# A change to a kernel

A Trainium2 kernel in raw Bass. Each change is traced through the code before it is run; then its result is given, and at the end why.

## The kernel

This version passes the check below. Parts that the changes do not touch are left out, as marked.

~~~python
from contextlib import ExitStack
import concourse.bass as bass
from concourse import mybir
F32 = mybir.dt.float32
F32R = mybir.dt.float32r
BF16 = mybir.dt.bfloat16
I32 = mybir.dt.int32
ALU = mybir.AluOpType
ACT = mybir.ActivationFunctionType
AX_X = mybir.AxisListType.X
P = 128
UNROLL = 4
class Tile:
    def __init__(self, loop, offset):
        self.loop, self.offset = loop, offset
        self.slot = offset % UNROLL
        self.half = offset % 2
    def times(self, size, add=0):
        if isinstance(self.loop, int):
            return self.offset * size + add
        return self.loop * (UNROLL * size) + (self.offset * size + add)
    def turn(self, size):
        whole = (self.offset // UNROLL + 1) * size
        return whole if isinstance(self.loop, int) else self.loop * size + whole
    def has(self, back):
        return not isinstance(self.loop, int) or self.offset >= back
class Count:
    def __init__(self, sem, per=1):
        self.sem, self.per, self.base = sem, per, 0
    def upto(self, tile, back=0):
        return tile.times(self.per, self.base + self.per * (1 - back))
    def all(self, n):
        return self.base + self.per * n
    def close(self, n):
        self.base += self.per * n
class Slots:
    def __init__(self, sems):
        self.sems, self.bases = sems, [0] * UNROLL
    def sem(self, tile):
        return self.sems[tile.slot]
    def landed(self, tile, back=0):
# ... lines 42 to 44 left out
    def close(self, n):
        self.bases = [v for _, v in self.used(n)]
def in_steps(eng, n, stages):
    deepest = max(lag for lag, _ in stages)
    first = -(-(deepest + UNROLL) // UNROLL)
    last = n // UNROLL
    def straight(steps):
        for s in steps:
            for lag, stage in stages:
                if 0 <= s - lag < n:
                    stage(Tile(0, s - lag))
    if last - first < 2:
        straight(range(n + deepest))
        return
    straight(range(first * UNROLL))
    with eng.Fori(first, last) as i:
        for j in range(UNROLL):
            for lag, stage in stages:
                stage(Tile(i, j - lag))
    straight(range(last * UNROLL, n + deepest))
def build(nc, x, src, dst, edge_weight, w_self0, b_self0, w_neigh0, b_neigh0, gamma, beta,
          w_self1, b_self1, w_neigh1, b_neigh1, w_neigh2, w_qkv, out):
    N, D = x.shape
    E = src.shape[0]
    DC = D // P
    NT = -(-N // P)
    NREST = N - (NT - 1) * P
    PAIRS = N // (2 * P)
    PAIR_REST = N - PAIRS * 2 * P
    ET = -(-E // P)
# ... lines 75 to 78 left out
    PAD_NODE = NT * P - 1
# ... lines 80 to 83 left out
    assert ER * ET == E and ER <= P and PAD_NODE >= N and D == DC * P and NT <= P and NT * P < 32768
# ... lines 85 to 89 left out
    values = [nc.dram_tensor(f"values{i}", [N, D], F32, kind="Internal").ap() for i in range(3)]
    ctx = ExitStack()
    with ctx:
        def sb(name, shape, dt, where=ctx):
            return where.enter_context(nc.sbuf_tensor(name, shape, dt))
        def pb(name, shape, dt, where):
            return where.enter_context(nc.psum_tensor(name, shape, dt))
        def sem(name):
            return ctx.enter_context(nc.semaphore(name))
# ... lines 99 to 107 left out
        node_idx = sb("node_idx", [P, NT], I32)
        var_term = sb("var_term", [P, 3], F32)
        mean_factor = sb("mean_factor", [P, 1], F32)
        last_scale = sb("last_scale", [P, NT], F32)
        same_run = sb("same_run", [P, EP], BF16)
        w_hi = [sb(f"w_hi{k}", [P, DC, D], F32R) for k in range(3)]
        w_lo = [sb(f"w_lo{k}", [P, DC, D], F32R) for k in range(3)]
        pool_steps = sem("pool_steps")
        rows_in = sem("rows_in")
# ... lines 117 to 140 stand in the diff
            src_all_i = sb("src_all_i", [P, E], I32, ph)
            src_all = sb("src_all", [P, EP], F32, ph)
            rec = sb("rec", [P, ET, 4], F32, ph)
            hi_i = sb("hi_i", [P, ET], I32, ph)
# ... lines 145 to 161 left out
            base = sb("base", [P, P], F32, ph)
# ... lines 163 to 204 left out
            scattered = slots("scattered")
            guard_out = sem("guard_out")
            back_in = sem("back_in")
            rows_ready = sem("rows_ready")
# ... lines 209 to 215 stand in the diff
                sp.wait_ge(edge_clear, 1)
                sp.dma_start(edge_ints[0:ER, 0, :], src.rearrange("(p t) -> p t", t=ET)).then_inc(edges_in, 16)
# ... lines 218 to 224 stand in the diff
                sp.wait_ge(guard_out, 32)
                for s, v in scattered.used(ET):
                    sp.wait_ge(s, v)
                for t in range(0, ET, 8):
# ... lines 229 to 231 left out
                sp.dma_start(same_run_row.rearrange("o (t l) -> (o t) l", l=P), same_t[:]).then_inc(rows_out, 16)
                sp.dma_start(sorted_src_row[:, 1:EP + 1].rearrange("o (t l) -> (o t) l", l=P), src_t[:])\
                    .then_inc(rows_out, 16)
                sp.dma_start(sorted_src_row[:, 0:1], guard[:, 0:1]).then_inc(rows_out, 16)
                sp.wait_ge(rows_out, 48)
                sp.dma_start(same_run[:], same_run_row[0, :].partition_broadcast(P)).then_inc(rows_in, 16)
            @block.gpsimd
            def _(pool):
                nc.gpsimd.iota(iota_i[:], [[1, P]], base=0, channel_multiplier=0).then_inc(iotas, 1)
                nc.gpsimd.iota(iota_part_i[:], [[0, 1]], base=0, channel_multiplier=1).then_inc(iotas, 1)
# ... lines 242 to 246 left out
                    pool.sem_inc(pool_steps, 1)
                    nc.gpsimd.indirect_dma_start(
                        records, bass.IndirectOffsetOnAxis(ap=cur_rank[:, t.slot:t.slot + 1], axis=0),
                        cur_rec[:, t.slot, :], None).then_inc(scattered.sem(t), 16)
# ... lines 251 to 257 stand in the diff
                        act.wait_ge(looked.sem, looked.upto(t, 2))
                    nc.scalar.activation(hot_hi_t[:, t.half, :], p_hot[t.half][:], ACT.Copy).then_inc(hot_copied.sem, 1)
                def copy_rec(t):
                    act.wait_ge(ranked.sem, ranked.upto(t))
                    if t.has(UNROLL):
                        act.wait_ge(scattered.sem(t), scattered.landed(t, 1))
                    nc.scalar.activation(cur_rec[:, t.slot, :].unsqueeze(1), rec[:, bass.ds(t.times(1), 1), :],
                                         ACT.Copy).then_inc(rec_copied.sem, 1)
                in_steps(act, ET, [(0, copy_hot), (3, copy_rec)])
            @block.vector
            def _(dve):
# ... lines 269 to 280 left out
                for k, (_, term) in enumerate(NESTED_VARIANCE):
# ... lines 282 to 309 left out
                in_steps(dve, ET, [(0, one_hot), (2, add_hist)])
                total = hist[:, ET * P:(ET + 1) * P]
                dve.wait_ge(hist_sum.sem, hist_sum.all(ET))
# ... lines 313 to 323 left out
                link(nc.vector.scalar_tensor_tensor(base[:], prefix[:], row_offset[:, 0:1], total, ALU.add, ALU.subtract))
                def make_table(t):
                    if t.has(2):
                        dve.wait_ge(looked.sem, looked.upto(t, 2))
                    nc.vector.tensor_tensor(table[:, t.half, 0:P], base[:], hist[:, bass.ds(t.times(P), P)],
# ... lines 329 to 343 left out
                def sum_rank(t):
                    column = bass.ds(t.times(1), 1)
                    dve.wait_ge(ranked.sem, ranked.upto(t))
                    if t.has(UNROLL):
                        dve.wait_ge(scattered.sem(t), scattered.landed(t, 1))
                    nc.vector.tensor_tensor(cur_rank[:, t.slot:t.slot + 1], rank_a[:, column], rank_b[:, column], ALU.add)\
                        .then_inc(rank_summed.sem, 1)
                dve.wait_ge(src_all_done, 1)
# ... lines 352 to 358 stand in the diff
                nc.vector.tensor_copy(src_t[:], back[:, 1:P + 1, 0]).then_inc(rows_ready, 1)
                for f in range(3):
                    last = nc.vector.tensor_copy(col_t[:, f, :], back[:, 1:P + 1, f + 1])
# ... lines 362 to 374 left out
            def _(pe):
# ... lines 376 to 382 left out
                in_steps(pe, ET, [(0, histogram)])
# ... lines 384 to 400 left out
                in_steps(pe, ET, [(0, turn), (1, look)])
# ... lines 402 to 404 left out
                for f, rows in enumerate((src_t[:], col_t[:, 0, :], col_t[:, 1, :], col_t[:, 2, :], last_t[:])):
# ... lines 406 to 418 left out
        product_done = Count(sem("product_done"))
# ... lines 420 to 434 left out
        class Norm:
            def __init__(self, name):
                self.mean = Count(sem(f"{name}_mean"))
                self.squares = Count(sem(f"{name}_squares"))
                self.std = Count(sem(f"{name}_std"))
                self.rstd = Count(sem(f"{name}_rstd"))
                self.scale = Count(sem(f"{name}_scale"))
                self.applied = Count(sem(f"{name}_applied"))
            def close(self, n, counts=None):
                for count in counts or (self.mean, self.squares, self.std, self.rstd, self.scale, self.applied):
                    count.close(n)
        norm_inner = Norm("inner")
# ... lines 447 to 452 left out
        def norm_steps(norm, y, y_ready, stats, junk, target, target_free, width=1):
            def column(t, k, w=1):
                return stats[:, t.slot, k:k + w]
            def mean(eng, t):
                eng.wait_ge(y_ready.sem, y_ready.upto(t))
                eng.tensor_tensor(column(t, NEG_MEAN), column(t, SUM), mean_factor[:], ALU.mult)\
                    .then_inc(norm.mean.sem, 1)
            def squares(act, t):
                act.wait_ge(norm.mean.sem, norm.mean.upto(t))
                nc.scalar.activation(junk[:, t.half, :], y[:, t.slot, :], ACT.Square, bias=column(t, NEG_MEAN),
                                     accum_out=column(t, SQUARES)).then_inc(norm.squares.sem, 1)
            def std(act, t):
                act.wait_ge(norm.squares.sem, norm.squares.upto(t))
                for k, (factor, _) in enumerate(NESTED_VARIANCE[:width]):
                    last = nc.scalar.activation(column(t, STD + k), column(t, SQUARES), ACT.Sqrt,
                                                bias=var_term[:, k:k + 1], scale=factor / D)
                last.then_inc(norm.std.sem, 1)
            def rstd(dve, t):
                dve.wait_ge(norm.std.sem, norm.std.upto(t))
                nc.vector.reciprocal(column(t, RSTD, width), column(t, STD, width)).then_inc(norm.rstd.sem, 1)
            def shift(eng, t):
                eng.wait_ge(norm.rstd.sem, norm.rstd.upto(t))
                if width == 1:
                    shifted = eng.tensor_tensor(column(t, SHIFT), column(t, RSTD), column(t, NEG_MEAN), ALU.mult)
                else:
                    shifted = eng.tensor_scalar(column(t, SHIFT, width), column(t, RSTD, width), column(t, NEG_MEAN),
                                                None, ALU.mult)
                shifted.then_inc(norm.scale.sem, 1)
            def apply(act, t):
                act.wait_ge(norm.scale.sem, norm.scale.upto(t))
                target_free(act, t)
                nc.scalar.activation(target(t), y[:, t.slot, :], ACT.Identity, bias=column(t, SHIFT),
                                     scale=column(t, RSTD)).then_inc(norm.applied.sem, 1)
            steps = dict(mean=mean, squares=squares, std=std, rstd=rstd, shift=shift, apply=apply)
            return lambda name, eng: lambda t: steps[name](eng, t)
# ... lines 488 to 493 left out
        def gather_rows(to, x_dram, cur, t, landed):
            nc.gpsimd.indirect_dma_start(to[:, t.slot, :], None, x_dram,
                                         bass.IndirectOffsetOnAxis(ap=cur[:, t.slot:t.slot + 1], axis=0))\
                .then_inc(landed.sem(t), 16)
        def scatter_steps(norm, cur, done, y_dram):
            def pick_last(t):
                if t.has(UNROLL):
                    nc.gpsimd.wait_ge(rows_scattered.sem(t), rows_scattered.landed(t, 1))
                pick_index(nc.gpsimd, t, last_picked, cur, last_idx)
            def scatter(t):
                nc.gpsimd.wait_ge(norm.applied.sem, norm.applied.upto(t))
                index_ready(nc.gpsimd, t, last_picked)
                nc.gpsimd.indirect_dma_start(
                    y_dram, bass.IndirectOffsetOnAxis(ap=cur[:, t.slot:t.slot + 1], axis=0),
                    done[:, t.slot, :], None, bounds_check=N - 1, oob_is_err=False).then_inc(rows_scattered.sem(t), 16)
            return pick_last, scatter
        def split_product(bank, hi, lo, slot, w_cols=slice(None)):
            for c in range(DC):
                for a, w in ((hi, w_hi), (hi, w_lo), (lo, w_hi)):
                    last = nc.tensor.matmul(bank, a[:, c, :], w[slot][:, c, w_cols],
# ... lines 514 to 520 stand in the diff
                cur = sb(f"cur_e{layer}", [P, UNROLL], I32, ph)
                hi = sb(f"edge_hi{layer}", [P, UNROLL, DC, P], F32R, ph)
                lo = sb(f"edge_lo{layer}", [P, UNROLL, DC, P], F32R, ph)
                rows = sb(f"rows{layer}", [P, UNROLL, D], F32, ph)
                bias_in = sb(f"bias_in_e{layer}", [P, 2, D], F32, ph)
                bias = sb(f"bias_e{layer}", [P, D], F32, ph)
                turned_bank = [pb(f"pt_e{layer}{k}", [P, DC, P], F32, ph) for k in range(2)]
                sums = sb(f"sums{layer}", [P, UNROLL, DC, P], F32, ph)
                product_bank = [pb(f"pp_e{layer}{k}", [P, D], F32, ph) for k in range(2)]
                if to_nodes:
                    own = sb(f"own{layer}", [P, UNROLL, D], F32, ph)
                    cur_own = sb(f"cur_own{layer}", [P, UNROLL], I32, ph)
                    cur_last = sb(f"cur_last{layer}", [P, UNROLL], I32, ph)
                    y = sb(f"y{layer}", [P, UNROLL, D], F32, ph)
                    junk = sb(f"junk_e{layer}", [P, 2, D], F32, ph)
                    stats = sb(f"stats{layer}", [P, UNROLL, STATS], F32, ph)
                    def rows_free(act, t):
                        if t.has(UNROLL):
# ... lines 539 to 551 stand in the diff
                        sp.dma_start(neigh_rows[EP:EP + 1, :], fill).then_inc(fill_stored.sem, 16)
                    def store(t):
                        sp.wait_ge(rows_done.sem, rows_done.upto(t))
                        sp.dma_start(neigh_rows[bass.ds(t.times(P), P), :], rows[:, t.slot, :])\
                            .then_inc(rows_stored.sem(t), 16)
                    if not to_nodes:
                        in_steps(sp, ET, [(0, store)])
                    for s, v in (rows_scattered if to_nodes else rows_stored).used(ET):
                        sp.wait_ge(s, v)
                    if biases:
                        sp.wait_ge(fill_stored.sem, fill_stored.all(1))
                @block.gpsimd
                def _(pool):
# ... lines 565 to 568 left out
                    def gather(t):
                        index_ready(pool, t, index_picked)
                        gather_rows(e, x_dram, cur, t, gathered)
# ... lines 572 to 575 left out
                    def gather_own(t):
                        index_ready(pool, t, own_picked)
                        gather_rows(own, x_dram, cur_own, t, gathered2)
                    if to_nodes:
                        in_steps(pool, ET, [(0, pick_neighbour), (4, pick_own), (10, pick_last),
                                            (0, gather), (4, gather_own), (10, scatter)])
                    else:
                        in_steps(pool, ET, [(0, pick_neighbour), (0, gather)])
                @block.scalar
                def _(act):
                    def weigh(t):
                        act.wait_ge(gathered.sem(t), gathered.landed(t))
                        nc.scalar.activation(e[:, t.slot, :], e[:, t.slot, :], ACT.Copy,
                                             scale=weight_at[:, bass.ds(t.times(1), 1)]).then_inc(scaled.sem, 1)
                    def high(t):
                        act.wait_ge(summed.sem, summed.upto(t))
# ... lines 592 to 605 stand in the diff
                        dve.wait_ge(consts_in.sem, consts_in.all(len(biases)))
                        nc.vector.tensor_tensor(bias[:], bias_in[:, 0, :], bias_in[:, 1, :], ALU.add)\
                            .then_inc(consts_made.sem, 1)
                    if layer == 0:
                        dve.wait_ge(rows_in, 16)
                    def run_sums(t):
# ... lines 612 to 617 left out
                        for c in range(DC):
# ... lines 619 to 623 left out
                    def low(t):
                        dve.wait_ge(high_done.sem, high_done.upto(t))
                        if t.has(UNROLL):
                            dve.wait_ge(product_done.sem, product_done.upto(t, UNROLL))
                        nc.vector.tensor_tensor(lo[:, t.slot], sums[:, t.slot], hi[:, t.slot].bitcast(F32),
                                                ALU.subtract).then_inc(low_done.sem, 1)
                    def rows_out(t):
                        dve.wait_ge(product_done.sem, product_done.upto(t))
                        if t.has(UNROLL):
                            dve.wait_ge(rows_stored.sem(t), rows_stored.landed(t, 1))
                        if not t.has(1):
                            dve.wait_ge(consts_made.sem, consts_made.all(1))
# ... lines 636 to 638 left out
                    def residual(t):
                        dve.wait_ge(product_done.sem, product_done.upto(t))
                        dve.wait_ge(gathered2.sem(t), gathered2.landed(t))
                        if t.has(UNROLL):
                            dve.wait_ge(norm_outer.applied.sem, norm_outer.applied.upto(t, UNROLL))
                        nc.vector.scalar_tensor_tensor(
                            y[:, t.slot, :], product_bank[t.half][:], 1.0, own[:, t.slot, :], ALU.mult, ALU.add,
# ... lines 646 to 655 stand in the diff
                        if by_weight:
                            pe.wait_ge(scaled.sem, scaled.upto(t))
                        else:
                            pe.wait_ge(gathered.sem(t), gathered.landed(t))
                        if t.has(2):
                            pe.wait_ge(summed.sem, summed.upto(t, 2))
                        for c in range(DC):
# ... lines 663 to 665 left out
                    def product(t):
# ... lines 667 to 670 left out
                        split_product(product_bank[t.half][:], hi[:, t.slot], lo[:, t.slot], slot)\
                            .then_inc(product_done.sem, 1)
                    in_steps(pe, ET, [(0, turn), (3, product)])
            for count in (index_picked, turned, summed, high_done, low_done, product_done):
# ... lines 675 to 679 left out
            if biases:
                consts_in.close(len(biases))
# ... lines 682 to 690 left out
        def node_phase(layer, x_dram, y_drams, slot, jobs):
            inner = layer == 0
            nested = not inner
            with ExitStack() as ph:
                xs = sb(f"x{layer}", [P, UNROLL, D], F32, ph)
                g = sb(f"g{layer}", [P, UNROLL, D], F32, ph)
                cur = sb(f"cur_n{layer}", [P, UNROLL], I32, ph)
                hi = sb(f"x_hi{layer}", [P, 2, DC, P], F32R, ph)
                lo = sb(f"x_lo{layer}", [P, 2, DC, P], F32R, ph)
                y = sb(f"y{layer}", [P, UNROLL, D], F32, ph)
                done = [sb(f"done{layer}{k}", [P, UNROLL, D], F32, ph) for k in range(len(y_drams))]
                junk = sb(f"junk_n{layer}", [P, 2, D], F32, ph)
                stats = sb(f"stats{layer}", [P, UNROLL, STATS], F32, ph)
                gamma_beta = sb(f"gamma_beta{layer}", [P, 2, D], F32, ph)
                turned_bank = [pb(f"pt_n{layer}{k}", [P, DC, P], F32, ph) for k in range(2)]
                product_bank = [pb(f"pp_n{layer}{k}", [P, D], F32, ph) for k in range(2)]
                if inner:
                    xb = sb("xb", [P, UNROLL, D], F32, ph)
# ... lines 709 to 715 stand in the diff
                    if t.has(UNROLL):
                        act.wait_ge(rows_stored.sem(t), rows_stored.landed(t, 1))
                if inner:
                    norm1 = norm_steps(norm_inner, y, y_done, stats, junk, None, None)
# ... lines 720 to 725 left out
                def _(sp):
                    for k, b in enumerate(rows_in):
                        sp.dma_start(gamma_beta[:, k, :], b.partition_broadcast(P)).then_inc(consts_in.sem, 16)
                    def load(t):
                        if t.has(UNROLL):
                            sp.wait_ge(y_done.sem, y_done.upto(t, UNROLL))
                            if inner:
                                sp.wait_ge(x_plus_beta.sem, x_plus_beta.upto(t, UNROLL))
                        n = NREST if isinstance(t.loop, int) and t.offset == NT - 1 else P
                        sp.dma_start(xs[0:n, t.slot, :], x_dram[bass.ds(t.times(P), n), :])\
                            .then_inc(x_landed.sem(t), 16)
                    def store(t):
                        n = NREST if isinstance(t.loop, int) and t.offset == NT - 1 else P
                        for k, y_dram in enumerate(y_drams):
                            applied = (norm_outer.applied, applied_twice)[k]
# ... lines 741 to 750 stand in the diff
                @block.gpsimd
                def _(pool):
                    def fetch(t):
                        if t.has(UNROLL):
# ... lines 755 to 758 left out
                    def add_beta(t):
                        pool.wait_ge(x_landed.sem(t), x_landed.landed(t))
# ... lines 761 to 764 left out
                    def apply_twice(t):
                        pool.wait_ge(norm_outer.scale.sem, norm_outer.scale.upto(t))
                        if t.has(UNROLL):
                            pool.wait_ge(stored_twice.sem(t), stored_twice.landed(t, 1))
# ... lines 769 to 772 left out
                    if inner:
                        in_steps(pool, NT, [(0, fetch), (2, add_beta), (3, norm1("mean", pool)),
                                            (6, norm2("mean", pool)), (8, norm2("shift", pool))])
                    else:
                        in_steps(pool, NT, [(0, fetch), (5, apply_twice)])
                @block.scalar
                def _(act):
                    def high(t):
                        act.wait_ge(turned.sem, turned.upto(t))
                        if t.has(2):
                            act.wait_ge(product_done.sem, product_done.upto(t, 2))
                        nc.scalar.activation(hi[:, t.half], turned_bank[t.half][:], ACT.Copy)\
                            .then_inc(high_done.sem, 1)
                    if inner:
                        stages = [(9, norm2("apply", act)), (0, high), (4, norm1("squares", act)),
                                  (7, norm2("squares", act)), (4, norm1("std", act)), (7, norm2("std", act))]
# ... lines 789 to 796 stand in the diff
                        dve.wait_ge(consts_in.sem, consts_in.all(len(rows_in)))
                    def low(t):
                        dve.wait_ge(high_done.sem, high_done.upto(t))
                        if t.has(2):
                            dve.wait_ge(product_done.sem, product_done.upto(t, 2))
                        nc.vector.tensor_tensor(lo[:, t.half], turned_bank[t.half][:], hi[:, t.half].bitcast(F32),
                                                ALU.subtract).then_inc(low_done.sem, 1)
                    def preact(t):
                        dve.wait_ge(product_done.sem, product_done.upto(t))
                        dve.wait_ge(gathered.sem(t), gathered.landed(t))
                        nc.vector.tensor_tensor(product_bank[t.half][:], product_bank[t.half][:], g[:, t.slot, :],
                                                ALU.add).then_inc(preact_done.sem, 1)
                    def residual(t):
                        dve.wait_ge(preact_done.sem, preact_done.upto(t))
                        if t.has(UNROLL):
                            if inner:
# ... lines 813 to 820 left out
                    def center(t):
                        dve.wait_ge(norm_inner.mean.sem, norm_inner.mean.upto(t))
# ... lines 823 to 842 left out
                    if inner:
                        stages = [(8, norm2("rstd", dve)), (2, preact), (5, norm1("rstd", dve)), (0, low),
                                  (4, center), (2, residual), (5, outer)]
# ... lines 846 to 853 stand in the diff
                        pe.wait_ge(x_landed.sem(t), x_landed.landed(t))
                        if t.has(2):
                            pe.wait_ge(low_done.sem, low_done.upto(t, 2))
                        for c in range(DC):
# ... lines 858 to 860 left out
                    def product(t):
# ... lines 862 to 864 left out
                        split_product(product_bank[t.half][:], hi[:, t.half], lo[:, t.half], slot)\
                            .then_inc(product_done.sem, 1)
                    in_steps(pe, NT, [(0, turn), (1, product)])
            for count in (index_picked, turned, high_done, low_done, product_done, preact_done, y_done):
                count.close(NT)
            for ring in [gathered, x_landed] + stores:
                ring.close(NT)
            consts_in.close(len(rows_in))
            norm_outer.close(NT)
            if nested:
                for count in (applied_twice, ratio_done):
                    count.close(NT)
            if inner:
                for count in (norm_inner.mean, norm_inner.squares, norm_inner.std, norm_inner.rstd):
                    count.close(NT)
                for count in (x_plus_beta, scaled_gamma, y2_done):
                    count.close(NT)
        def attention(x_dram, y_dram):
            with ExitStack() as keep:
# ... lines 884 to 886 left out
                query_product(x_dram, y_dram, v_all, scores)
                softmax_terms(scores, exps)
                weighted_sums(v_all, exps, x_dram, y_dram)
        def query_product(x_dram, y_dram, v_all, scores):
            with ExitStack() as ph:
                e = [sb(f"e_{side}", [P, UNROLL, D], F32, ph) for side in ("src", "dst")]
                cur = [sb(f"cur_{side}", [P, UNROLL], I32, ph) for side in ("src", "dst")]
                hi = [sb(f"hi_{side}", [P, 2, DC, P], F32R, ph) for side in ("src", "dst")]
                lo = [sb(f"lo_{side}", [P, 2, DC, P], F32R, ph) for side in ("src", "dst")]
# ... lines 896 to 898 left out
                turned_bank = [pb(f"pt_{side}", [P, DC, P], F32, ph) for side in ("src", "dst")]
                banks = {n: [pb(f"p{n}{k}", [P, D], F32, ph) for k in range(2)] for n in "qkv"}
                landed = [gathered, gathered2]
# ... lines 902 to 909 left out
                def _(sp):
                    def rows_of(dram, t):
                        if isinstance(t.loop, int) and t.offset == PAIRS:
# ... lines 913 to 915 left out
                    def load(t):
                        if t.has(UNROLL):
                            sp.wait_ge(out_stored.sem(t), out_stored.landed(t, 1))
                        rows, place = rows_of(x_dram, t)
                        sp.dma_start(place, rows).then_inc(x_landed.sem(t), 16)
                    def store(t):
                        sp.wait_ge(out_scaled.sem, out_scaled.upto(t))
                        rows, place = rows_of(y_dram, t)
                        sp.dma_start(rows, place).then_inc(out_stored.sem(t), 16)
                    in_steps(sp, ET, [(1, load), (3, store)])
# ... lines 926 to 928 left out
                def _(pool):
                    def gather(t):
# ... lines 931 to 935 left out
                        for side in range(2):
                            gather_rows(e[side], x_dram, cur[side], t, landed[side])
                    in_steps(pool, ET, [(0, gather)])
                @block.scalar
                def _(act):
                    def high(t):
                        act.wait_ge(turned.sem, turned.upto(t))
                        if t.has(2):
                            act.wait_ge(product_done.sem, product_done.upto(t, 2))
                        for side in range(2):
                            last = nc.scalar.activation(hi[side][:, t.half], turned_bank[side][:], ACT.Copy)
                        last.then_inc(high_done.sem, 1)
                    def copy_q(t):
# ... lines 949 to 951 left out
                        nc.scalar.activation(q[:, t.half, :], banks["q"][t.half][:], ACT.Copy,
                                             scale=float(FH) ** -0.5).then_inc(q_copied.sem, 1)
                    def copy_v(t):
                        act.wait_ge(product_done.sem, product_done.upto(t))
                        nc.scalar.activation(v_all[:, bass.ds(t.times(D), D)], banks["v"][t.half][:], ACT.Copy)\
                            .then_inc(v_copied.sem, 1)
                    in_steps(act, ET, [(0, high), (2, copy_q), (2, copy_v)])
                @block.vector
                def _(dve):
                    def low(t):
                        dve.wait_ge(high_done.sem, high_done.upto(t))
                        if t.has(2):
                            dve.wait_ge(product_done.sem, product_done.upto(t, 2))
                        for side in range(2):
                            last = nc.vector.tensor_tensor(lo[side][:, t.half], turned_bank[side][:],
                                                           hi[side][:, t.half].bitcast(F32), ALU.subtract)
                        last.then_inc(low_done.sem, 1)
                    def score(t):
                        dve.wait_ge(product_done.sem, product_done.upto(t))
# ... lines 971 to 979 left out
                    def last_norm(t):
                        dve.wait_ge(x_landed.sem(t), x_landed.landed(t))
                        for k in range(2):
                            if isinstance(t.loop, int) and t.offset == PAIRS and k == 1:
# ... lines 984 to 988 left out
                    in_steps(dve, ET, [(0, low), (2, score), (2, last_norm)])
                @block.tensor
                def _(pe):
                    def turn(t):
                        for side in range(2):
                            pe.wait_ge(landed[side].sem(t), landed[side].landed(t))
                        if t.has(1):
                            pe.wait_ge(low_done.sem, low_done.upto(t, 1))
                        for side in range(2):
                            for c in range(DC):
# ... lines 999 to 1001 left out
                    def product(t):
# ... lines 1003 to 1009 left out
                        split_product(banks["k"][t.half][:], hi[1][:, t.half], lo[1][:, t.half], K_SLOT)
                        split_product(banks["v"][t.half][:], hi[1][:, t.half], lo[1][:, t.half], V_SLOT)\
                            .then_inc(product_done.sem, 1)
                    in_steps(pe, ET, [(0, turn), (1, product)])
            for count in (both_picked, turned, high_done, low_done, product_done):
# ... lines 1015 to 1018 left out
        def softmax_terms(scores, exps):
            with ExitStack() as ph:
# ... lines 1021 to 1037 left out
                def _(pe):
                    for n, t0 in enumerate(groups):
# ... lines 1040 to 1052 left out
                def _(act):
                    for n, t0 in enumerate(groups):
                        act.wait_ge(heads_turned, n + 1)
                        nc.scalar.activation(by_head[:, t0 * P:(t0 + PER) * P], head_bank[n % 2][:], ACT.Copy)\
# ... lines 1057 to 1060 left out
                def _(dve):
# ... lines 1062 to 1072 left out
                    nc.vector.tensor_tensor(by_head[:], by_head[:], most[:], ALU.subtract).then_inc(shifted, 1)
                    dve.wait_ge(exps_turned, 1)
                    nc.vector.tensor_copy(exps[:], exp_bank[:]).then_inc(exps_copied, 1)
        def weighted_sums(v_all, exps, x_dram, y_dram):
            with ExitStack() as ph:
# ... lines 1078 to 1101 left out
                def rows_free(act, t):
                    if t.has(UNROLL):
                        act.wait_ge(rows_scattered.sem(t), rows_scattered.landed(t, 1))
                norm = norm_steps(norm_outer, y, y_done, stats, junk, lambda t: rows[:, t.slot, :], rows_free)
                pick_last, scatter = scatter_steps(norm_outer, cur_last, rows, y_dram)
                block = ph.enter_context(nc.Block())
                @block.sync
                def _(sp):
# ... lines 1110 to 1113 left out
                def _(pool):
# ... lines 1115 to 1118 left out
                    def gather_own(t):
                        index_ready(pool, t, index_picked)
                        gather_rows(own_rows, x_dram, cur_own, t, gathered)
                    in_steps(pool, ET, [(0, pick_own), (9, pick_last), (0, gather_own), (9, scatter)])
                @block.vector
                def _(dve):
# ... lines 1125 to 1157 left out
                    def residual(t):
                        dve.wait_ge(divided.sem, divided.upto(t))
                        dve.wait_ge(gathered.sem(t), gathered.landed(t))
# ... lines 1161 to 1163 left out
                    in_steps(dve, ET, [(0, match), (3, guard_denominator), (0, weigh), (3, invert), (3, divide),
                                       (5, norm("rstd", dve)), (3, residual), (5, norm("shift", dve)),
                                       (3, norm("mean", dve))])
                @block.tensor
                def _(pe):
# ... lines 1169 to 1188 left out
                    in_steps(pe, ET, [(0, own), (1, carried)])
                @block.scalar
                def _(act):
                    def copy_sums(t):
# ... lines 1193 to 1196 left out
                        nc.scalar.activation(sums[:, t.slot, 0:D], sum_bank[t.slot][:], ACT.Copy)\
                            .then_inc(totals_copied.sem, 1)
                        nc.scalar.activation(sums[:, t.slot, D:D + HEADS], den_bank[t.slot][:], ACT.Copy)\
                            .then_inc(totals_copied.sem, 1)
                    in_steps(act, ET, [(4, norm("squares", act)), (6, norm("apply", act)), (4, norm("std", act)),
# ... lines 1202 to 1205 left out
            rows_scattered.close(ET)
            norm_outer.close(ET)
        edge_phase(0, x, 0, (b_self0, b_neigh0), [(w_neigh1, 2)])
        node_phase(0, x, [values[0]], 1, [(w_self1, 0)])
# ... lines 1210 to 1216 stand in the diff
        "L0_gnn_ln_gamma", "L0_gnn_ln_beta", "L1_gnn_self_w", "L1_gnn_self_b", "L1_gnn_neigh_w", "L1_gnn_neigh_b",
        "L2_gnn_weight", "L3_gnn_W"]
_TURNED = {"L0_gnn_W_self", "L0_gnn_W_neigh", "L1_gnn_self_w", "L1_gnn_neigh_w", "L2_gnn_weight"}
def kernel(**inputs):
# ... lines 1221 to 1235 left out
~~~

## The check

Each version is built for the chip and then run in the instruction-level simulator with its race detector on. The run must end, and the outputs must be finite and agree with the reference within bounds. A version can fail by a data race, a semaphore race, a deadlock, NaN or inf, wrong values, a read of memory that it has not written, or a refusal by the build. The simulator fills memory that was never written with NaN and refuses most reads of bytes that still belong to an earlier tile.

## Change 1, to the kernel above

~~~diff
--- before.py
+++ after.py
@@ -117,24 +117,41 @@
         weight_landed = sem("weight_landed")
         weight_hi_done = sem("weight_hi_done")
         weight_lo_done = sem("weight_lo_done")
-        weights_split = [0]
-        def weight_split_steps(where, jobs):
-            stage = sb(f"w_stage_{weights_split[0]}", [P, len(jobs), DC, D], F32, where)
-            base = weights_split[0]
-            weights_split[0] += len(jobs)
-            def load(sp):
-                for k, (w, _) in enumerate(jobs):
-                    sp.dma_start(stage[:, k], w.rearrange("(c p) n -> p c n", p=P)).then_inc(weight_landed, 16)
-            def high(act):
-                act.wait_ge(weight_landed, 16 * (base + len(jobs)))
-                for k, (_, slot) in enumerate(jobs):
-                    nc.scalar.activation(w_hi[slot][:], stage[:, k], ACT.Copy).then_inc(weight_hi_done, 1)
-            def low(dve):
-                for k, (_, slot) in enumerate(jobs):
-                    dve.wait_ge(weight_hi_done, base + k + 1)
-                    nc.vector.tensor_tensor(w_lo[slot][:], stage[:, k], w_hi[slot][:].bitcast(F32),
-                                            ALU.subtract).then_inc(weight_lo_done, 1)
-            return load, high, low
+        weights_split, weights_loaded = [0], [0]
+        class WeightSplit:
+            def __init__(self, where, jobs, landed=None):
+                self.jobs = jobs
+                self.chunks_before = DC * weights_split[0]
+                self.landed = landed or weight_landed
+                self.landed_value = 16 * len(jobs) if landed else 16 * (weights_loaded[0] + len(jobs))
+                weights_loaded[0] += 0 if landed else len(jobs)
+                self.stage = sb(f"w_stage_{weights_split[0]}", [P, len(jobs), DC, D], F32, where)
+                weights_split[0] += len(jobs)
+            def load(self, sp):
+                for k, (w, _) in enumerate(self.jobs):
+                    sp.dma_start(self.stage[:, k], w.rearrange("(c p) n -> p c n", p=P)).then_inc(self.landed, 16)
+            def high_chunk(self, act, n):
+                k, c = divmod(n, DC)
+                act.wait_ge(self.landed, self.landed_value)
+                nc.scalar.activation(w_hi[self.jobs[k][1]][:, c], self.stage[:, k, c], ACT.Copy)\
+                    .then_inc(weight_hi_done, 1)
+            def low_chunk(self, dve, n):
+                k, c = divmod(n, DC)
+                slot = self.jobs[k][1]
+                dve.wait_ge(weight_hi_done, self.chunks_before + n + 1)
+                nc.vector.tensor_tensor(w_lo[slot][:, c], self.stage[:, k, c], w_hi[slot][:, c].bitcast(F32),
+                                        ALU.subtract).then_inc(weight_lo_done, 1)
+            def high(self, act):
+                for n in range(DC * len(self.jobs)):
+                    self.high_chunk(act, n)
+            def low(self, dve):
+                for n in range(DC * len(self.jobs)):
+                    self.low_chunk(dve, n)
+            def early(self, chunk, eng):
+                def stage(t):
+                    if isinstance(t.loop, int) and t.offset < DC * len(self.jobs):
+                        chunk(eng, t.offset)
+                return stage
         with ExitStack() as ph:
             edge_ints = sb("edge_ints", [P, 2, ET], I32, ph)
             weight_in = sb("weight_in", [P, ET], F32, ph)
@@ -209,7 +226,7 @@
             rows_out = sem("rows_out")
             cols_mm = sem("cols_mm")
             cols_ready = sem("cols_ready")
-            w_load, w_high, w_low = weight_split_steps(ph, [(w_neigh0, 0), (w_self0, 1)])
+            first_weights = WeightSplit(ph, [(w_neigh0, 0), (w_self0, 1)])
             block = ph.enter_context(nc.Block())
             @block.sync
             def _(sp):
@@ -218,7 +235,7 @@
                 sp.dma_start(edge_ints[0:ER, 1, :], dst.rearrange("(p t) -> p t", t=ET)).then_inc(edges_in, 16)
                 sp.dma_start(weight_in[0:ER, :], edge_weight.rearrange("(p t) -> p t", t=ET)).then_inc(edges_in, 16)
                 sp.dma_start(src_all_i[:], src.partition_broadcast(P)).then_inc(src_all_in, 16)
-                w_load(sp)
+                first_weights.load(sp)
                 sp.wait_ge(edge_clear, 2)
                 sp.dma_start(records[0:1, :], guard[:]).then_inc(guard_out, 16)
                 sp.dma_start(records[EP + 1:EP + 2, :], guard[:]).then_inc(guard_out, 16)
@@ -251,7 +268,7 @@
                 in_steps(pool, ET, [(0, scatter_records)])
             @block.scalar
             def _(act):
-                w_high(act)
+                first_weights.high(act)
                 def copy_hot(t):
                     act.wait_ge(hot_turned.sem, hot_turned.upto(t))
                     if t.has(2):
@@ -352,7 +369,7 @@
                 in_steps(dve, ET, [(0, make_table), (3, sum_rank), (2, rank)])
                 dve.wait_ge(nodes_mm, 1)
                 nc.vector.tensor_scalar(node_idx[:], p_misc[:, 128:128 + NT], float(EP), None, ALU.min)
-                w_low(dve)
+                first_weights.low(dve)
                 dve.wait_ge(back_in, 16 * (ET // 8))
                 nc.vector.tensor_tensor(same_t[:], back[:, 1:P + 1, 0], back[:, 0:P, 0], ALU.is_equal)\
                     .then_inc(rows_ready, 1)
@@ -514,7 +531,7 @@
                                             start=(c == 0 and a is hi and w is w_hi),
                                             stop=(c == DC - 1 and a is lo))
             return last
-        def edge_phase(layer, x_dram, slot, biases, jobs, y_dram=None):
+        def edge_phase(layer, x_dram, slot, biases, jobs, late_jobs=(), y_dram=None):
             by_weight, by_degree, to_nodes = layer == 2, layer == 0, y_dram is not None
             with ExitStack() as ph:
                 e = sb(f"e{layer}", [P, UNROLL, D], F32, ph)
@@ -539,13 +556,16 @@
                             act.wait_ge(rows_scattered.sem(t), rows_scattered.landed(t, 1))
                     norm = norm_steps(norm_outer, y, y_done, stats, junk, lambda t: rows[:, t.slot, :], rows_free)
                     pick_last, scatter = scatter_steps(norm_outer, cur_last, rows, y_dram)
-                w_load, w_high, w_low = weight_split_steps(ph, jobs)
+                weights = WeightSplit(ph, jobs)
+                late_weights = WeightSplit(ph, late_jobs, sem("late_weight_landed")) if late_jobs else None
                 block = ph.enter_context(nc.Block())
                 @block.sync
                 def _(sp):
                     for k, b in enumerate(biases):
                         sp.dma_start(bias_in[:, k, :], b.partition_broadcast(P)).then_inc(consts_in.sem, 16)
-                    w_load(sp)
+                    weights.load(sp)
+                    if late_jobs:
+                        late_weights.load(sp)
                     if biases:
                         sp.wait_ge(consts_made.sem, consts_made.all(1))
                         fill = bias_in[0:1, 0, :] if by_degree else bias[0:1, :]
@@ -592,14 +612,15 @@
                         if t.has(UNROLL):
                             act.wait_ge(product_done.sem, product_done.upto(t, UNROLL))
                         nc.scalar.activation(hi[:, t.slot], sums[:, t.slot], ACT.Copy).then_inc(high_done.sem, 1)
-                    stages = [(2, high)]
+                    stages = [(2, high), (3, weights.early(weights.high_chunk, act))]
                     if by_weight:
                         stages = [(0, weigh)] + stages
                     if to_nodes:
                         stages += [(6, norm("squares", act)), (6, norm("std", act)), (8, norm("apply", act))]
                     in_steps(act, ET, stages)
-                    act.wait_ge(product_done.sem, product_done.all(ET))
-                    w_high(act)
+                    if late_jobs:
+                        act.wait_ge(product_done.sem, product_done.all(ET))
+                        late_weights.high(act)
                 @block.vector
                 def _(dve):
                     if biases:
@@ -646,10 +667,13 @@
                             accum_out=stats[:, t.slot, SUM:SUM + 1]).then_inc(y_done.sem, 1)
                     if to_nodes:
                         in_steps(dve, ET, [(7, norm("rstd", dve)), (5, residual), (7, norm("shift", dve)),
-                                           (2, low), (5, norm("mean", dve)), (1, run_sums)])
+                                           (2, low), (5, norm("mean", dve)), (1, run_sums),
+                                           (4, weights.early(weights.low_chunk, dve))])
                     else:
-                        in_steps(dve, ET, [(2, low), (4, rows_out), (1, run_sums)])
-                    w_low(dve)
+                        in_steps(dve, ET, [(2, low), (4, rows_out), (1, run_sums),
+                                           (4, weights.early(weights.low_chunk, dve))])
+                    if late_jobs:
+                        late_weights.low(dve)
                 @block.tensor
                 def _(pe):
                     def turn(t):
@@ -709,7 +733,7 @@
                     y2 = sb("y_outer", [P, UNROLL, D], F32, ph)
                     stats2 = sb("stats_outer", [P, UNROLL, STATS], F32, ph)
                     centered = sb("centered", [P, 2, D], F32, ph)
-                w_load, w_high, w_low = weight_split_steps(ph, jobs)
+                weights = WeightSplit(ph, jobs)
                 rows_in = [gamma, beta] if inner else []
                 stores = [rows_stored, stored_twice][:len(y_drams)]
                 def done_free(act, t):
@@ -741,10 +765,10 @@
                             sp.wait_ge(applied.sem, applied.upto(t))
                             sp.dma_start(y_dram[bass.ds(t.times(P), n), :], done[k][0:n, t.slot, :])\
                                 .then_inc(stores[k].sem(t), 16)
-                    def weights(t):
+                    def load_weights(t):
                         if isinstance(t.loop, int) and t.offset == 0:
-                            w_load(sp)
-                    in_steps(sp, NT, [(0, load), (3, weights), (11 if inner else 7, store)])
+                            weights.load(sp)
+                    in_steps(sp, NT, [(0, load), (3, load_weights), (11 if inner else 7, store)])
                     for ring in stores:
                         for s, v in ring.used(NT):
                             sp.wait_ge(s, v)
@@ -789,8 +813,7 @@
                     else:
                         stages = [(5, norm1("apply", act)), (0, high), (3, norm1("squares", act)),
                                   (3, norm1("std", act))]
-                    in_steps(act, NT, stages)
-                    w_high(act)
+                    in_steps(act, NT, stages + [(5, weights.early(weights.high_chunk, act))])
                 @block.vector
                 def _(dve):
                     if inner:
@@ -846,8 +869,7 @@
                     else:
                         stages = [(4, norm1("rstd", dve)), (2, preact), (4, norm1("shift", dve)), (2, residual),
                                   (0, low), (4, ratio), (2, norm1("mean", dve))]
-                    in_steps(dve, NT, stages)
-                    w_low(dve)
+                    in_steps(dve, NT, stages + [(6, weights.early(weights.low_chunk, dve))])
                 @block.tensor
                 def _(pe):
                     def turn(t):
@@ -1210,7 +1232,7 @@
         edge_phase(1, values[0], 2, (b_self1, b_neigh1), [(w_neigh2, 1)])
         Q_SLOT, K_SLOT, V_SLOT = 2, 0, 1
         node_phase(1, values[0], [values[1], values[2]], 0, [(w_qkv[:, 0:D], Q_SLOT)])
-        edge_phase(2, values[1], 1, (), [(w_qkv[:, D:2 * D], K_SLOT), (w_qkv[:, 2 * D:3 * D], V_SLOT)],
+        edge_phase(2, values[1], 1, (), [(w_qkv[:, D:2 * D], K_SLOT)], [(w_qkv[:, 2 * D:3 * D], V_SLOT)],
                    y_dram=values[2])
         attention(values[2], out)
 _INS = ["x", "src", "dst", "edge_weight", "L0_gnn_W_self", "L0_gnn_b_self", "L0_gnn_W_neigh", "L0_gnn_b_neigh",
~~~

### Trace

1. Hunks in order.
- `weight_split_steps` becomes class `WeightSplit`. It keeps two counters, `weights_split` and `weights_loaded`, counts `weight_hi_done` per chunk, accepts an optional own landing semaphore, and adds an `early` stage.
- First phase: three calls are renamed (slots 0 and 1).
- `edge_phase` gains `late_jobs=()` and a second stage buffer. SP loads both sets. ACT gains `(3, early high)` and DVE gains `(4, early low)`. The wait on `product_done.all(ET)` stays only for late jobs.
- `node_phase`: SP's `weights` is renamed `load_weights`. ACT gains `(5, early high)` and DVE `(6, early low)`, replacing the calls after the loops.
- Layer 2 call: K goes to slot 0 as a normal job, V to slot 1 as a late job.

2. Semaphore values. Construction order is first (2 jobs), edge0, node0, edge1, node1, edge2 K, edge2 V. On `weight_landed` the targets are 16*(0+2)=32, then 48, 64, 80, 96, 112. V has its own semaphore and target 16, and `weights_loaded[0] += 0 if landed else len(jobs)` leaves the shared count alone. `chunks_before` is DC times 0, 2, 3, 4, 5, 6, 7. Each `high_chunk` increments once, so when chunk n of a split is done the count is exactly `chunks_before + n + 1`. ACT issues K before V, and its queue is strict FIFO, so the values rise in that order.

3. Can one wait be met by a different DMA's increments? The Trainium skill warns that two DMAs in flight sharing a semaphore can fill a count early, and 16 engines post separately. In the first phase both loads are awaited together at 32. In edge2, K and V are in flight together but use `weight_landed` and `late_weight_landed`. In every other phase one load flies, and ACT awaited the previous total in an earlier block. Each target is therefore the full total of what that semaphore can have received.

4. Does the early write hit a weight slot the products are reading? Removing the wait in edge0 and edge1 makes this the main question. The calls give:
- edge0: products use slot 0, writes slot 2.
- node0: products use 1, writes 0.
- edge1: products use 2, writes 1.
- node1: products use 0, writes Q to 2.
- edge2: products use 1, writes K to 0 early, V to 1 late.
Only V shares the slot in use. For V, `act.wait_ge(product_done.sem, product_done.all(ET))` stands before `late_weights.high(act)`. DVE's `low_chunk` for V waits for `weight_hi_done`, which follows that wait, so `w_lo[1]` is also safe. The old contents of the other slots were last read in an earlier block.

5. Are all chunks emitted? `early` acts only when `isinstance(t.loop, int) and t.offset < DC * len(self.jobs)`. Every early set has one job. A product bank is `[P, D]` F32 and is written as one matmul output; the one-bank rule caps D at 512, so DC is at most 4 and offsets 0..3 are needed.
- edge0/1 ACT: deepest 3, `first` = ceil(7/4) = 2, steps 0..7, lag 3 gives offsets 0..4.
- edge0/1 DVE: deepest 4, `first` = 2, steps 0..7, lag 4 gives 0..3. This is exactly enough for DC=4.
- edge2 ACT: deepest 8, `first`=3, lag 3 gives 0..8. DVE: deepest 7, `first`=3, lag 4 gives 0..7.
- node0 ACT: deepest 9, `first`=4, lag 5 gives 0..10. DVE: deepest 8, `first`=3, lag 6 gives 0..5.
- node1 ACT: deepest 5, `first`=3, lag 5 gives 0..6. DVE: deepest becomes 6, `first`=ceil(10/4)=3, lag 6 gives 0..5.
Inside `Fori` the loop variable is not an int, so nothing is emitted. In the tail, offsets start at `last * UNROLL - lag`, beyond `first*4 - lag`, so no chunk repeats. The short case runs everything straight once. The stage also needs n at least DC. The values of ET and NT are not printed, though `ET // 8` groups put ET well above 4.

6. The node1 DVE change of `deepest` from 4 to 6 moves two items: 12 straight steps instead of 8 and a tail ending at n+6. The printed stages guard with `0 <= s - lag < n`, so each tile still appears once. In the loop, s - lag is at least 12 - 6 = 6, so `has` returning true for every looped tile stays correct up to UNROLL.

7. Can the new waits form a cycle? ACT's `high_chunk` waits only on a DMA. In edge phases SP issues `weights.load(sp)` before its wait on `consts_made`. In node phases `load_weights(0)` falls at step 3, where `load` has not reached its UNROLL waits and no `store` has begun. So the DMA always starts.

DVE edge step n+4: `low(n+2)` precedes `low_chunk(n)` and already needs `high_done(n+2)`, issued by ACT at step n+4. ACT placed `high_chunk(n)` at the end of step n+3. The chunk wait therefore asks nothing beyond what `low` demands. DVE node step n+6: `low(n+6)` has lag 0 and needs ACT's `high(n+6)`, while `high_chunk(n)` was at step n+5. The same containment holds. With n=0 in an edge phase, DVE step 4 follows `low(2)`, and ACT's chunk 0 was at step 3.

8. Write, read and landing. `stage[:, k, c]` is written by SP's DMA, read by ACT after `landed_value`, and read by DVE after ACT's increment, so the DMA is ordered through ACT. `w_hi[slot][:, c]` is read by DVE only after its own chunk count. Shapes: w_hi slice `[P, D]`, stage slice `[P, D]`, w_lo slice `[P, D]`; SBUF F32 into F32R, the same operand kinds as before, now per chunk. Two SBUF inputs both start at partition 0, so the quadrant hazard does not arise.

9. Space and names. Edge2 formerly held one stage of two jobs and now holds two of one, so the bytes are equal. Names are `w_stage_6` and `w_stage_7`, unique because `weights_split` advances at construction. One semaphore is added once, since only layer 2 passes `late_jobs`. In `node_phase` the rename to `load_weights` avoids shadowing `weights`. `y_dram` is passed by keyword, so the new positional parameter takes only V.

10. Hidden lines on `weight_lo_done` readers are not printed; its count now grows per chunk and the printed code never waits on it.

11. Weighing: no fault was found. The riskiest access is the early overwrite of weight slots during products. The slot table closes it for all but V, and `act.wait_ge(product_done.sem, product_done.all(ET))` closes V. The tightest count is the DVE prologue of edge0/1, with exactly four offsets. The remaining doubt is sizes not printed (NT against DC). The forecast is that the version passes.

Verdict before the run: it passes the check (chance of passing: 90 in 100).

### Result

The version passed the check.

## Why change 1 passed

A near version failed with a semaphore race:

~~~text
SemaphoreRace: Activation (I-6280) waits for semaphore $102 weight_landed >= 112, which can be met by SP (I-5714) (incremented it to 112) and also by SP (I-5715) (incremented it to 128): on hardware the wait may pass after either.
~~~

From that version to this one:

~~~diff
--- before.py
+++ after.py
@@ -118,17 +118,20 @@
         weight_hi_done = sem("weight_hi_done")
         weight_lo_done = sem("weight_lo_done")
-        weights_split = [0]
+        weights_split, weights_loaded = [0], [0]
         class WeightSplit:
-            def __init__(self, where, jobs):
+            def __init__(self, where, jobs, landed=None):
                 self.jobs = jobs
-                self.landed_before, self.chunks_before = weights_split[0], DC * weights_split[0]
+                self.chunks_before = DC * weights_split[0]
+                self.landed = landed or weight_landed
+                self.landed_value = 16 * len(jobs) if landed else 16 * (weights_loaded[0] + len(jobs))
+                weights_loaded[0] += 0 if landed else len(jobs)
                 self.stage = sb(f"w_stage_{weights_split[0]}", [P, len(jobs), DC, D], F32, where)
                 weights_split[0] += len(jobs)
             def load(self, sp):
                 for k, (w, _) in enumerate(self.jobs):
-                    sp.dma_start(self.stage[:, k], w.rearrange("(c p) n -> p c n", p=P)).then_inc(weight_landed, 16)
+                    sp.dma_start(self.stage[:, k], w.rearrange("(c p) n -> p c n", p=P)).then_inc(self.landed, 16)
             def high_chunk(self, act, n):
                 k, c = divmod(n, DC)
-                act.wait_ge(weight_landed, 16 * (self.landed_before + len(self.jobs)))
+                act.wait_ge(self.landed, self.landed_value)
                 nc.scalar.activation(w_hi[self.jobs[k][1]][:, c], self.stage[:, k, c], ACT.Copy)\
                     .then_inc(weight_hi_done, 1)
@@ -555,5 +558,5 @@
                     pick_last, scatter = scatter_steps(norm_outer, cur_last, rows, y_dram)
                 weights = WeightSplit(ph, jobs)
-                late_weights = WeightSplit(ph, late_jobs) if late_jobs else None
+                late_weights = WeightSplit(ph, late_jobs, sem("late_weight_landed")) if late_jobs else None
                 block = ph.enter_context(nc.Block())
                 @block.sync
~~~

The likeliest break was layer 2, where SP issues `weights.load(sp)` and then `late_weights.load(sp)` with no wait between, so K's and V's DMAs are in flight together.

The near version counted both on `weight_landed`. `landed_before` was 6 for K and 7 for V, giving targets 16*(6+1) = 112 and 16*(7+1) = 128. The message shows exactly this: Activation waits for 112, which SP's first DMA or its second, raising the count to 128, may meet. The Trainium skill's DMA page gives the rule: with two DMAs in flight on one semaphore, early engine completions of the second can fill the count before the first has landed. ACT could then split stale bytes of K.

This version passes `sem("late_weight_landed")`. V's target is 16*1 = 16 on that semaphore, and `weights_loaded[0] += 0 if landed else len(jobs)` leaves `weight_landed` at 112 in total, all of it needed for K's wait. In the first phase two loads share a semaphore, but the wait is for their full sum, 32.

The early writes hit slots 2, 0, 1, 2 and 0 while products read 0, 1, 2, 0 and 1. V, bound for the slot in use, stays behind `product_done.all(ET)`.

On a chip. No chip run of this version is shown, and a pass in the simulator leaves that open.

The trace in hindsight. The forecast was right. Step 3 decided it: it named K and V in flight together on separate semaphores, and step 2 had the targets 112 and 16, which recount correctly. Step 4's slot table and step 5's offsets also recount correctly.

One detail in step 7 is false: "ACT placed `high_chunk(n)` at the end of step n+3". In edge2 the squares, std and apply stages are appended after it; it is still issued within step n+3, so the absence of a cycle stands.

The pass settles for these inputs the doubt about NT against DC, and step 10's about left-out readers of `weight_lo_done`. Step 5's remark on ET was an inference from `ET // 8`.

To carry over. When a change puts two DMA loads in flight and waits for them separately, check that each wait has its own semaphore or asks for the total of everything in flight on it, and that moving one load off a shared semaphore also takes it out of the later targets.
